# A change to a kernel

A Trainium2 kernel in raw Bass. Each change is traced through the code before it is run; then its result is given, and at the end why.

## The inputs

From the reference program:

~~~python
kernel_name = 'mk_adaln_d2_jaxref_r8_ff32f7'
~~~

The reference program's inputs, by name, type and shape:

~~~text
L0_attn_x: float32 [1, 1024, 512]
L0_attn_Wq: float32 [512, 512]
L0_attn_Wk: float32 [128, 512]
L0_attn_Wv: float32 [128, 512]
L0_attn_Wo: float32 [512, 512]
L0_ffn_gate_w: float32 [512, 8]
L0_ffn_up_w: float32 [512, 1024]
L0_ffn_down_w: float32 [1024, 512]
L0_ffn_fc1_w: float32 [512, 256]
L0_ffn_fc2_w: float32 [256, 512]
L0_ffn_expert_w: float32 [256, 256]
L0_ffn_ln_gamma: float32 [512]
L0_ffn_ln_beta: float32 [512]
L0_c: float32 [1, 512]
L0_wmod: float32 [512, 3072]
L1_attn_w_down: float32 [128, 512]
L1_attn_b_down: float32 [128]
L1_attn_w_up: float32 [512, 128]
L1_attn_b_up: float32 [512]
L1_attn_gate1: float32 []
L1_attn_hy_in_w: float32 [552, 128]
L1_attn_hy_conv_w: float32 [288, 1, 7]
L1_attn_hy_conv_b: float32 [288]
L1_attn_hy_dt_bias: float32 [4]
L1_attn_hy_A_log: float32 [4]
L1_attn_hy_D: float32 [4]
L1_attn_hy_fcD_w: float32 [4, 256]
L1_attn_hy_norm_w: float32 [256]
L1_attn_hy_out_w: float32 [128, 256]
L1_ffn_w1: float32 [1376, 512]
L1_ffn_w3: float32 [1376, 512]
L1_ffn_w2: float32 [512, 1376]
L1_ffn_lora_A1: float32 [16, 512]
L1_ffn_lora_B1: float32 [1376, 16]
L1_ffn_lora_A3: float32 [16, 512]
L1_ffn_lora_B3: float32 [1376, 16]
L1_ffn_lora_A2: float32 [16, 1376]
L1_ffn_lora_B2: float32 [512, 16]
L1_c: float32 [1, 512]
L1_wmod: float32 [512, 3072]
~~~

## The kernel

This version passes the check below. Parts that the changes do not touch are left out, as marked.

~~~python
from contextlib import ExitStack
import concourse.bass as bass
from concourse import mybir
F32 = mybir.dt.float32
F32R = mybir.dt.float32r
I32 = mybir.dt.int32
BF16 = mybir.dt.bfloat16
ALU = mybir.AluOpType
ACT = mybir.ActivationFunctionType
AXX = mybir.AxisListType.X
P = 128
T = 1024
D = 512
NT = T // P
KC = D // P
# ... lines 16 to 20 left out
HID0, LAT, NE = 1024, 256, 8
HC0 = HID0 // P
# ... lines 23 to 30 left out
HT_W, ACT_W, WR_W = 0, 8192, 8192 + 22528
X_B = SB0 + 4 * AR_WORDS
XN_B = X_B + 16384
RAW_B = XN_B + 8192
# ... lines 35 to 39 left out
class Order:
# ... lines 41 to 43 left out
    def add(self, name):
        assert name not in self.at, name
        self.at[name] = (self.n, 0)
        self.n += 1
# ... lines 48 to 51 left out
    def before(self, name, turn=0):
        base, per = self.at[name]
        return base + turn * per if per else base
# ... lines 55 to 59 left out
    def add(self, name, bank=None):
        assert name not in self.at, name
        if bank is None:
            bank = self.next
            self.next = (self.next + 1) % 8
        self.at[name] = (bank, self.count[bank], 0)
        self.count[bank] += 1
# ... lines 67 to 77 left out
    def get(self, name, turn=0):
        b, c, per = self.at[name]
        return b, (c + turn * per if per else c)
MIXER = [("mid", 0, 0), ("in", 0, 0), ("fd", 0, 0), ("ln", 0, 1), ("mid", 0, 1), ("out", 0, 0), ("in", 0, 1),
         ("scale", 0, 0), ("fd", 0, 1), ("in", 1, 0), ("out", 0, 1), ("fd", 1, 0), ("scale", 0, 1), ("in", 1, 1),
         ("lora", 0, 0), ("out", 1, 0), ("fd", 1, 1), ("scale", 1, 0), ("out", 1, 1), ("up", 0, 0), ("scale", 1, 1),
         ("up", 0, 1), ("up", 1, 0), ("up", 1, 1)]
# ... lines 85 to 87 left out
MIXER_DVE = [("fd", 0, 0), ("rows", 0, 0), ("dg", 0, 0), ("scale", 0, 0), ("fd", 0, 1), ("centred", 0, 0),
             ("centred", 0, 1), ("dg", 0, 1), ("fd", 1, 0), ("scale", 0, 1), ("rest", 0, 0), ("merge", 0, 0),
             ("rest", 0, 1), ("dg", 1, 0), ("fd", 1, 1), ("scale", 1, 0), ("dg", 1, 1), ("up", 0, 0), ("scale", 1, 1),
             ("up", 0, 1), ("up", 1, 0), ("up", 1, 1)]
# ... lines 92 to 98 left out
def plan():
    banks, pieces, prods = Banks(), Order(), Order()
    banks.add("mod0", bank=0)
    banks.add("mod0T", bank=1)
    for c in range(KC):
        banks.add(("ln", 0, 0, c), bank=2 + c)
    banks.add(("k", 0), bank=6)
    for c in range(KC):
        banks.add(("ln", 0, 1, c), bank=c)
    for name, b in ((("q", 0, 0), 7), (("k", 1), 4), (("q", 0, 1), 5), (("v", 0), 6), (("v", 1), 7), (("q", 1, 0), 4),
                    (("q", 1, 1), 5), (("q", 2, 0), 6), (("q", 2, 1), 7), (("vT", 0), 4), (("vT", 1), 5),
                    (("q", 3, 0), 6), (("q", 3, 1), 7)):
        banks.add(name, bank=b)
    banks.attn = list(banks.count)
    banks.add("modT")
    for hf in range(2):
        for c in range(KC):
            banks.add(("aT", hf, c))
    def turned(L, hf):
        for c in range(KC):
# ... lines 119 to 124 stand in the diff
        banks.add(("gate", hf))
        for m in range(2):
# ... lines 127 to 137 stand in the diff
        if t == 6:
            turned(2, 0)
    for kind, y, hf in MIXER:
        if kind == "ln":
            turned(2, 1)
        elif kind == "mid":
            banks.add(("mid", hf))
        elif kind == "in":
            for m in range(2):
                banks.add(("xs", y, hf, m))
            for m in range(2):
                banks.add(("z", y, hf, m))
        elif kind == "fd":
            for m in range(2):
                banks.add(("fd", y, hf, m))
        elif kind == "out":
            banks.add(("hout", y, hf))
            banks.add(("ssq", y, hf))
# ... lines 156 to 161 left out
        elif kind == "up":
# ... lines 163 to 165 left out
    for hf in range(2):
# ... lines 167 to 174 left out
    banks.loop([x for j in range(2) for x in
                [("lora", "L", j), ("lora3", "L", j), ("h1", "L", j, 0), ("h3", "L", j, 0),
                 ("h1", "L", j, 1), ("h3", "L", j, 1)]], HC1 // 2 - 1)
    for k in range(W2_AHEAD):
        banks.add(("lora2", k))
    for hf in range(2):
        banks.add(("h1", "E", 0, hf))
        banks.add(("h3", "E", 0, hf))
    for q in range(2):
        for t in range(4):
            banks.add(("down", q, t), bank=4 * q + t)
# ... lines 186 to 188 left out
    for k in range(2):
        pieces.add(("wqkv", k))
    for k in range(2):
        pieces.add(("wo", k))
    pieces.add("fc1")
    pieces.add("gate")
    pieces.add("expert")
    pieces.add("fc2")
    pieces.loop([("up", 0), ("down", 0), ("up", 1), ("down", 1)], HC0 // 2)
    pieces.add("hout")
    pieces.add("wup")
    for c in range(3):
        pieces.add(("w13", c))
    pieces.loop([("w13", "L", 0), ("w13", "L", 1)], HC1 // 2 - 1)
    base = pieces.at[("w13", 0)][0]
    pieces.at[("w13", "even")] = (base + 2, 2)
    pieces.at[("w13", "last")] = (base + HC1 - 1, 0)
    for k in range(W2_PIECES):
        pieces.add(("w2", k))
    prods.loop([("up", j, hf) for j in range(2) for hf in range(2)], HC0 // 2)
    for hf in range(2):
# ... lines 210 to 212 left out
    for hf in range(2):
        prods.add(("g", "E", 0, hf))
    return banks, pieces, prods
def width(i, kh):
    return min(P * (i + 1), 512) if kh == 0 else P * (i - 3)
def score_units():
    units = []
    for i in range(NT):
# ... lines 221 to 226 left out
LATER = next(s for s, (i, _, _, _) in enumerate(SUNITS) if i >= NT // 2)
# ... lines 228 to 265 left out
ROUNDS = NT + 1
def transposed_units():
    units = []
    for r in range(ROUNDS):
        for p in range(4):
            if r <= p:
                units.append((r, p))
            else:
                i = NT - 1 - p
                units.append((i, i) if r == p + 1 else (r - p - 2, i))
    return units
def strip(i):
    return min(i, NT - 1 - i)
def att_slot(i):
    return i if i < 4 else NT + 3 - i
# ... lines 281 to 286 left out
for i in range(NT):
    assert sorted(j for j, k in TUNITS if k == i) == list(range(i + 1))
FIRST_J = [next(j for j, k in TUNITS if k == i) for i in range(NT)]
LAST_J = [[j for j, k in TUNITS if k == i][-1] for i in range(NT)]
DIAG = [[k for k in range(4 * r, 4 * r + 4) if TUNITS[k][0] == TUNITS[k][1]] for r in range(ROUNDS)]
DIAGS_TO = [sum(len(DIAG[q]) for q in range(r + 1)) for r in range(ROUNDS)]
assert DIAGS_TO[-1] == NT
POOL_MASKED = 1
def masks_by_gpsimd(n, r):
    return NT * (n - POOL_MASKED) + DIAGS_TO[r]
def adaln_two_blocks(nc, a, out):
    banks, pieces, prods = plan()
    with ExitStack() as ctx:
# ... lines 300 to 321 left out
        K = 256
        hT = [ar(HT_W, KC, T), ar(HT_W + KC * T, KC, T)]
        x = at("x", [P, NT, D], F32, X_B)
        xnb = at("xnb", [P, 4, D], F32, XN_B)
        raw = at("raw", [P, 2, 1024], F32, RAW_B)
# ... lines 327 to 329 left out
        vtok = at("vtok", [P, NT, P], F32, ACT_B + 81920)
        wkv = at("wkv", [P, KC, 2 * P], F32, ACT_B + 64 * 1024)
        vr = at("vr", [P, NT, 32], F32, ACT_B + 81920 + 4096)
# ... lines 333 to 349 left out
        att = at("att", [P, NT, D], F32, WR_B + 16 * 1024)
# ... lines 351 to 357 left out
        aTr = [ar(ACT_W, KC, T), ar(ACT_W + 16 * K, KC, T)]
        u = [ar(ACT_W, HC0, T), ar(ACT_W + 32 * K, HC0, T)]
# ... lines 360 to 362 left out
        WexT = [ar(ACT_W + 84 * K, 2, LAT), ar(ACT_W + 86 * K, 2, LAT)]
# ... lines 364 to 368 left out
        Wd0 = [ar(WR_W, HC0, D), ar(WR_W + 16 * K, HC0, D)]
        Wf2 = [ar(WR_W + 32 * K, 2, D), ar(WR_W + 36 * K, 2, D)]
# ... lines 371 to 387 left out
        rt = at("rt", [P, NT, D], F32, WR_B + 16 * 1024)
# ... lines 389 to 401 left out
        ident = at("ident", [P, P], F32)
# ... lines 403 to 423 left out
        mxp = at("mxp", [P, 2, G, NT], F32)
        nm = at("nm", [P, G * NT], F32)
        rec = at("rec", [P, 2, G, 4], F32)
        top = at("top", [P, NT, 8], F32)
        s2 = at("s2", [P, NT], F32)
# ... lines 429 to 433 left out
        ps = ctx.enter_context(nc.psum_tensor("ps", [P, 8, 512], F32))
# ... lines 435 to 438 left out
        full_b = [sem(f"bank{b}_full") for b in range(8)]
        read_b = [sem(f"bank{b}_read") for b in range(8)]
        raw_in = [sem(f"raw{s}_loaded") for s in range(2)]
        piece_done, piece_scaled = sem("piece_split"), sem("piece_scaled")
# ... lines 443 to 478 left out
        pr_first, pr_hi, pr_lo = sem("factor_ready"), sem("product_hi_ready"), sem("product_lo_ready")
# ... lines 480 to 492 left out
        def filled(eng, job, turn=0):
            b, n = banks.get(job, turn)
            eng.wait_ge(full_b[b], n + 1)
            return b
        def evacuated(eng, job, turn=0):
            b, n = banks.get(job, turn)
            eng.wait_ge(read_b[b], n + 1)
        def bank_of(eng, job, turn=0):
            b, n = banks.get(job, turn)
            if not (isinstance(n, int) and n == 0):
                eng.wait_ge(read_b[b], n)
            return b
        def piece_slot(name):
            return pieces.at[name][0] % 2
        def raw_loaded(eng, name, turn=0):
            base, per = pieces.at[name]
            eng.wait_ge(raw_in[base % 2], 16 * (base // 2 + 1) + (8 * per * turn if per else 0))
            return base % 2
        def weights(eng, name, turn=0):
            eng.wait_ge(piece_done, pieces.before(name, turn) + 1)
# ... lines 513 to 546 left out
        def _(sp):
            def load_piece(name, src, cols_, turn=0):
                n = pieces.before(name, turn)
                s = piece_slot(name)
                if not (isinstance(n, int) and n < 2):
                    sp.wait_ge(piece_done, n - 1)
                sp.dma_start(raw[:, s, 0:cols_], src).then_inc(raw_in[s], 16)
# ... lines 554 to 558 left out
            sp.dma_start(ident[:, :], a["ident"]).then_inc(ident_in, 16)
# ... lines 560 to 629 left out
            for k in range(2):
                load_piece(("wo", k), a["wo"][:, 1024 * k:1024 * (k + 1)], 1024)
            load_piece("fc1", a["fc1"], 1024)
            load_piece("gate", a["gate"], KC * NE)
            load_piece("expert", a["expert"], 2 * LAT)
            load_piece("fc2", a["fc2"], 1024)
# ... lines 636 to 639 left out
            with sp.Fori(0, HC0 // 2) as i:
                for j in range(2):
                    for kind in ("up", "down"):
                        load_piece((kind, j), a[kind][bass.ds(2 * i + j, 1)].rearrange("o p n -> (o p) n"), D, i)
            filled(sp, ("up", 1, 1), HC0 // 2 - 1)
# ... lines 645 to 647 left out
            filled(sp, ("routed", NT - 1))
# ... lines 649 to 656 left out
            weights(sp, "wup")
# ... lines 658 to 670 left out
            sp.wait_ge(r_ready, NT)
# ... lines 672 to 678 left out
            for t in range(NT):
                evacuated(sp, ("down", t // 4, t % 4))
                sp.dma_start(out[t * P:(t + 1) * P, :], x[:, t, :]).then_inc(out_done, 16)
            sp.wait_ge(out_done, 16 * NT)
        @block.tensor
        def _(pe):
            def mm(outp, lhs, rhs, start, stop):
                return nc.tensor.matmul(outp, lhs, rhs, start=start, stop=stop, skip_group_check=True)
            def mm3(outp, lhs, rhs, start, stop):
                mm(outp, lhs[0], rhs[0], start, False)
                mm(outp, lhs[0], rhs[1], False, False)
                return mm(outp, lhs[1], rhs[0], False, stop)
            def hilo(pair, f):
                return f(pair[0]), f(pair[1])
            def ln_turn(L, hf):
                pe.wait_ge(ln_xn, 8 * L + 4 * hf + 4)
                for c in range(KC):
                    b = bank_of(pe, ("ln", L, hf, c))
                    for t in range(4):
                        last = nc.tensor.transpose(ps[:, b, t * P:(t + 1) * P], xnb[:, t, c * P:(c + 1) * P],
                                                   ident[:, :])
                    last.then_inc(full_b[b], 1)
# ... lines 701 to 714 left out
            b = bank_of(pe, "mod0")
# ... lines 716 to 720 left out
            last.then_inc(full_b[b], 1)
            evacuated(pe, "mod0")
            pe.wait_ge(ident_in, 16)
            b = bank_of(pe, "mod0T")
            for k in range(2):
                last = nc.tensor.transpose(ps[:, b, k * P:(k + 1) * P], full[:, 0, k * P:(k + 1) * P], ident[:, :])
            last.then_inc(full_b[b], 1)
            ln_turn(0, 0)
            def project(name, hf, w, fresh=False, chunks=range(KC)):
                b = bank_of(pe, name) if chunks[0] == 0 else banks.get(name)[0]
                for kc in chunks:
                    if fresh:
                        evacuated(pe, ("ln", 0, hf, kc))
                    last = mm(ps[:, b, :], w[:, kc, :], h0T[:, kc, tok[hf]], kc == 0, kc == KC - 1)
                if chunks[-1] == KC - 1:
                    last.then_inc(full_b[b], 1)
# ... lines 737 to 742 left out
            def values_turn(hf):
                evacuated(pe, ("v", hf))
                b = bank_of(pe, ("vT", hf))
                for t in range(4):
                    last = nc.tensor.transpose(ps[:, b, tl(t)], full[:, hf, tl(t)], ident[:, :])
                last.then_inc(full_b[b], 1)
# ... lines 749 to 756 left out
            def s_unit(h, s):
# ... lines 758 to 760 left out
                before = slots_before(h, s)
                if before >= 2:
                    pe.wait_ge(s_read, before - 1)
# ... lines 764 to 773 left out
            def max_turn(h):
                pe.wait_ge(s_read, slots_before(h, NS) - 1)
                pe.wait_ge(nm_ready, h + 1)
                nc.tensor.transpose(ps[0:32, 0, 0:P], nm[:, :], ident[:, :]).then_inc(s_full, 1)
# ... lines 778 to 810 left out
            def ctx_turn(n, at):
                for b in range(2):
                    pe.wait_ge(s_read, at + b - 1)
                    pe.wait_ge(o_copied, 2 * n + b + 1)
                    for g in range(G):
                        last = nc.tensor.transpose(ps[:, 2 * b, tl(g)], ot[:, b, tl(g)], ident[:, :])
# ... lines 817 to 871 left out
            b = bank_of(pe, "modT")
            nc.tensor.transpose(ps[:, b, 0:40], full[0:40, 1, 0:P], ident[0:40, 0:40]).then_inc(full_b[b], 1)
            pe.wait_ge(s_read, ctx_at(NKV - 1) + 2)
            for hf in range(2):
                for c in range(KC):
                    b = bank_of(pe, ("aT", hf, c))
                    for t in range(4):
                        last = nc.tensor.transpose(ps[:, b, tl(t)], att[:, att_slot(4 * hf + t), c * P:(c + 1) * P], ident[:, :])
                    last.then_inc(full_b[b], 1)
            weights(pe, ("wo", 1))
            for t in range(NT):
                b = bank_of(pe, ("wo", t))
                if t == 0:
                    for kc in range(KC):
                        pe.wait_ge(sp_hi, kc + 1)
                        mm(ps[:, b, :], aTr[0][:, kc, tl(t)], Wo[0][:, kc, :], kc == 0, False)
                        mm(ps[:, b, :], aTr[0][:, kc, tl(t)], Wo[1][:, kc, :], False, False)
                    for kc in range(KC):
                        evacuated(pe, ("aT", 0, kc))
                        last = mm(ps[:, b, :], aTr[1][:, kc, tl(t)], Wo[0][:, kc, :], False, kc == KC - 1)
                    last.then_inc(full_b[b], 1)
                    continue
                if t == 4:
                    for c in range(KC):
                        evacuated(pe, ("aT", 1, c))
                for kc in range(KC):
# ... lines 898 to 903 stand in the diff
                weights(pe, "gate")
                b = bank_of(pe, ("gate", hf))
                first_after_ln(1, hf, ps[0:NE, b, :], Wg).then_inc(full_b[b], 1)
                for m in range(2):
                    b = bank_of(pe, ("fc1", hf, m))
                    for kc in range(KC):
                        last = mm3(ps[:, b, :], hilo(Wf1, lambda w: w[:, m, kc, :]),
                                   hilo(hT, lambda h: h[:, kc, tok[hf]]), kc == 0, kc == KC - 1)
# ... lines 912 to 924 stand in the diff
            for t in range(NT):
                last = nc.tensor.transpose(ps[:, b, NE * t:NE * t + NE], lg[:, tl(t)], ident[0:NE, 0:NE])
            last.then_inc(full_b[b], 1)
            with pe.Fori(0, HC0 // 2) as i:
                for j in range(2):
                    weights(pe, ("up", j), i)
                    for hf in range(2):
                        b = bank_of(pe, ("up", j, hf), i)
                        for kc in range(KC):
# ... lines 934 to 962 stand in the diff
                               kc == 0, kc == 1)
                last.then_inc(full_b[b], 1)
                if t == 6:
                    ln_turn(2, 0)
            def lora(name, c, turn=0):
                for which, (kind, o) in enumerate((("lora", 0), ("lora3", HC1 * P))):
                    b = bank_of(pe, (kind, *name), turn)
                    for kc in range(KC):
                        last = mm(ps[:, b, kc * P:(kc + 1) * P],
                                  Ast[:, 512 * which + kc * P:512 * which + (kc + 1) * P],
                                  Bst[:, bass.ds(o + c * P, P)], True, True)
                    last.then_inc(full_b[b], 1)
            for kind, y, hf in MIXER:
                src = midf if y == 0 else hof
                if kind == "ln":
                    ln_turn(2, 1)
                elif kind == "mid":
                    pe.wait_ge(mixw_in, 48)
                    b = bank_of(pe, ("mid", hf))
                    for kc in range(KC):
                        evacuated(pe, ("ln", 2, hf, kc))
                        last = mm(ps[:, b, :], Wdn[:, kc, :], h2T[:, kc, tok[hf]], kc == 0, kc == KC - 1)
                    last.then_inc(full_b[b], 1)
                elif kind == "in":
                    if y == 0:
                        evacuated(pe, ("mid", hf))
                    else:
                        pe.wait_ge(ho_ready, hf + 1)
                    for job, m0 in (("xs", 2), ("z", 0)):
                        for m in range(2):
                            b = bank_of(pe, (job, y, hf, m))
                            mm(ps[:, b, :], Whi[:, m0 + m, :], src[:, tok[hf]], True, True).then_inc(full_b[b], 1)
                elif kind == "fd":
                    for m in range(2):
                        evacuated(pe, ("xs", y, hf, m))
                    for m in range(2):
                        b = bank_of(pe, ("fd", y, hf, m))
                        for kc in range(2):
                            last = mm(ps[:, b, :], Wfd[:, kc, m, :], xs[:, kc, tok[hf]], kc == 0, kc == 1)
                        last.then_inc(full_b[b], 1)
                elif kind == "out":
                    weights(pe, "hout")
                    b = bank_of(pe, ("hout", y, hf))
# ... lines 1006 to 1008 left out
                    last.then_inc(full_b[b], 1)
                    pe.wait_ge(sq_ready, 4 * y + 2 * hf + 2)
                    b = bank_of(pe, ("ssq", y, hf))
# ... lines 1012 to 1014 left out
                    last.then_inc(full_b[b], 1)
                elif kind == "scale":
                    pe.wait_ge(dg_ready, 2 * y + hf + 1)
                    b = bank_of(pe, ("rbc", y, hf))
                    mm(ps[:, b, :], ones[:, :], dg[:, :, :].rearrange("p t n -> p (t n)"), True, True)\
                        .then_inc(full_b[b], 1)
# ... lines 1021 to 1024 left out
                elif kind == "up":
                    weights(pe, "wup")
                    pe.wait_ge(ho_ready, 2 + y + 1)
                    for t in (4 * y + 2 * hf, 4 * y + 2 * hf + 1):
                        b = bank_of(pe, ("wup", t))
                        mm(ps[:, b, :], hof[:, tl(t)], Wuo[:, :], True, True).then_inc(full_b[b], 1)
            def gated(name, piece, slot, halves=(0, 1), turn=0, fresh=False, whiches=(0, 1)):
                weights(pe, piece, turn)
                for hf in halves:
                    for which in whiches:
                        kind = ("h1", "h3")[which]
                        b = bank_of(pe, (kind, *name, hf), turn)
                        if fresh and which == 0:
                            first_after_ln(3, hf, ps[:, b, :], [w[:, 0, :, :] for w in W13[slot]]).then_inc(full_b[b], 1)
                            continue
                        for kc in range(KC):
                            last = mm3(ps[:, b, :], hilo(W13[slot], lambda w: w[:, which, kc, :]),
                                       hilo(hT, lambda h: h[:, kc, tok[hf]]), kc == 0, kc == KC - 1)
                        last.then_inc(full_b[b], 1)
            def lora2(c):
                b = bank_of(pe, ("lora2", c))
                mm(ps[:, b, :], Ast[:, 1024 + c * P:1024 + (c + 1) * P], Bst[:, 2 * HC1 * P:2 * HC1 * P + D], True, True)\
                    .then_inc(full_b[b], 1)
# ... lines 1048 to 1063 left out
            def down(q, c, t):
                b = bank_of(pe, ("down", q, t)) if c == 0 else banks.get(("down", q, t))[0]
                last = mm3(ps[:, b, :], hilo(gT, lambda h: h[:, c, tl(4 * q + t)]), W2[c], c == 0, c == HC1 - 1)
                if c == HC1 - 1:
                    last.then_inc(full_b[b], 1)
            for k in range(W2_AHEAD, W2_AHEAD + 4):
                lora2(k)
            for q in range(1):
                for c in range(HC1):
                    if W2_AHEAD + 4 + c < HC1:
                        lora2(W2_AHEAD + 4 + c)
                    if c in (0, HC1 - 1):
                        pe.wait_ge(pr_lo, 2 * HC0 + 2 * (HC1 - 1 if c == 0 else HC1))
                    weights(pe, ("w2", c // 2))
                    for t in range(4):
                        down(0, c, t)
            for t in range(4):
                for c in range(HC1):
                    down(1, c, t)
        @block.scalar
        def _(act):
# ... lines 1085 to 1097 left out
            def split_hi(job, dst):
                b = filled(act, job)
                A(dst, ps[:, b, :], ACT.Copy).then_inc(sp_hi, 1)
# ... lines 1101 to 1108 left out
            def sort_queries(k):
                s = raw_loaded(act, ("wqkv", k))
                for c in range(2):
                    ins = A(wq[:, 2 * k + c, :].rearrange("p (n g d) -> p g n d", n=NKV, g=G),
                            raw[:, s, c * D:(c + 1) * D].rearrange("p (g n d) -> p g n d", g=G, n=NKV),
                            ACT.Copy).then_inc(wq_sorted, 1)
                act.wait_ge(wq_sorted, 2 * k + 2)
                nc.scalar.sem_inc(piece_done, 1)
# ... lines 1117 to 1119 left out
            def queries_out(c, hf):
                b = filled(act, ("q", c, hf))
                A(qraw[c - 1][:, tok[hf]], ps[:, b, :], ACT.Copy).then_inc(read_b[b], 1)
                evacuated(act, ("q", c, hf))
                nc.scalar.sem_inc(q_raw, 1)
# ... lines 1125 to 1130 left out
            evacuated(act, "mod0T")
# ... lines 1132 to 1151 left out
                queries_out(3, hf)
            def copy_ctx(n):
                act.wait_ge(pv_done, n * ROUNDS + ROUNDS)
                if n:
                    act.wait_ge(s_full, ctx_at(n - 1) + 2)
                for b in range(2):
                    A(ot[:, b, :], ps[:, 6 + b, :], ACT.Copy).then_inc(o_copied, 1)
            def head_body(n):
                for k in range(NTU):
                    if k == 2 and n:
                        copy_ctx(n - 1)
                    act.wait_ge(t_full, n * NTU + k + 1)
                    if k >= PRING or n:
                        act.wait_ge(pv_done, n * ROUNDS + (k - PRING) // 4 + 1)
                    A(pr[:, k % PRING, :], ps[:, 4 + k % 2, :], ACT.Exp, scale=float(DH) ** -0.5).then_inc(exp_done, 1)
            for n in range(NKV):
                head_body(n)
            copy_ctx(NKV - 1)
# ... lines 1170 to 1184 stand in the diff
                b = filled(act, name, i)
                A(full[:, s, :], ps[:, b, :], ACT.Relu).then_inc(pr_first, 1)
                evacuated(act, name, i)
                A(u[0][:, bass.ds(2 * i + j, 1), tok[hf]].rearrange("p o n -> p (o n)"), xnb[:, s, :], ACT.Copy)\
                    .then_inc(pr_hi, 1)
            def down_hi(i, j):
                s = raw_loaded(act, ("down", j), i)
                A(Wd0[0][:, bass.ds(2 * i + j, 1), :].rearrange("p o n -> p (o n)"), raw[:, s, 0:D], ACT.Copy)\
                    .then_inc(dn_hi, 1)
            def up_turn(i, more):
                for j in range(2):
                    if j == 0:
                        down_hi(i, 1)
                    elif more:
                        down_hi(i + 1, 0)
                    for hf in range(2):
                        relu_unit(i, j, hf)
            ln_split(act, 1, 1)
            down_hi(0, 0)
# ... lines 1204 to 1212 stand in the diff
                    for c in range(KC):
                        ln_second(0, c)
                if t >= 2:
                    act.wait_ge(y_var, t - 1)
                b = filled(act, ("routed", t))
                A(full[:, t % 2, :], ps[:, b, :], ACT.Copy, scale=s2[:, t:t + 1]).then_inc(read_b[b], 1)
            def load_table(kind, k):
                A(unused[:, k:k + 1], eps[:, :], kind)
            def w13_hi(piece, slot, job, turn=0):
                evacuated(act, job, turn)
                A(W13[slot][0][:, :, :, :].rearrange("p a c n -> p (a c n)"), raw[:, piece_slot(piece), :], ACT.Copy)\
                    .then_inc(w_hi, 1)
            def squares(y, hf):
                for m in range(2):
                    act.wait_ge(yz_ready, 4 * y + 2 * hf + m + 1)
                    if y == 1:
                        filled(act, ("ssq", 0, hf))
# ... lines 1230 to 1232 left out
            for kind, y, hf in MIXER_ACT:
# ... lines 1234 to 1255 left out
                elif kind == "out":
# ... lines 1257 to 1262 left out
                    evacuated(act, ("hout", y, hf))
                    nc.scalar.sem_inc(hor_ready, 1)
# ... lines 1265 to 1269 left out
                    nc.scalar.sem_inc(read_b[b], 1)
# ... lines 1271 to 1283 left out
            def gate_hi(i, name, c, hf):
                s = prods.at[("g", *name, hf)][0] % 2
                evacuated(act, ("h3", *name, hf), i)
# ... lines 1287 to 1309 left out
            def w2_hi(c):
                act.wait_ge(w2_scaled, c + 1)
                A(W2[c][0], raw[:, piece_slot(("w2", c // 2)), D * (c % 2):D * (c % 2) + D], ACT.Copy).then_inc(w_hi, 1)
# ... lines 1313 to 1321 left out
        def _(dve):
# ... lines 1323 to 1338 left out
            def ln_norm(L, hf, tiles=range(4)):
                dve.wait_ge(ln_rstd, 2 * L + hf + 1)
                if 2 * L + hf:
                    before = divmod(2 * L + hf - 1, 2)
                    if before[0] in SPLIT_LNS:
                        ln_split(dve, *before)
                    else:
                        filled(dve, ("ln", *before, KC - 1))
# ... lines 1347 to 1349 left out
            def ln_full(L, hf):
# ... lines 1351 to 1361 left out
                for c in range(1, KC, 2):
                    evacuated(dve, ("ln", L, hf, c))
                    V.tensor_tensor(hT[1][:, c, tok[hf]], turned_chunk(L, hf, c), hT[0][:, c, tok[hf]].bitcast(F32),
                                    ALU.subtract).then_inc(ln_lo_v, 1)
            def split_lo(order_n, job, hi, dst):
                dve.wait_ge(sp_hi, order_n + 1)
                b = banks.get(job)[0]
                V.tensor_tensor(dst, ps[:, b, :], hi.bitcast(F32), ALU.subtract).then_inc(read_b[b], 1)
# ... lines 1370 to 1388 left out
            def first_modulation():
                dve.wait_ge(ident_in, 16)
                V.tensor_copy(identb[:, :], ident[:, :]).then_inc(k_ones, 1)
# ... lines 1392 to 1402 left out
            def rope_end(n):
                evacuated(dve, ("q", 0, n // 2) if n % 2 else ("k", n // 2))
# ... lines 1405 to 1496 left out
            dve.wait_ge(maxp_init, 1)
            def swap_queries(c):
                dve.wait_ge(q_raw, 2 * c)
                for half in range(2):
                    V.stream_shuffle(qsw[c - 1][:, tok[half]], qraw[c - 1][:, tok[half]], swap).then_inc(sw_done, 1)
            for s in range(NS):
                s_unit(0, s)
                if s in (8, 14):
                    swap_queries(1 + (8, 14).index(s))
            evacuated(dve, ("vT", 1))
            maxima(0)
            for s in range(AHEAD):
                s_unit(1, s)
            swap_queries(3)
            for n in range(NKV - 1):
                head_body(n, True, n < NKV - 2, n > 0)
            dve.wait_ge(ga_in, 16)
# ... lines 1514 to 1535 stand in the diff
                if t % 4 == 3:
                    evacuated(dve, ("wo", t))
                    ln_stat(t // 4, 3)
                    ln_finish(1, t // 4)
                if t == 3:
                    dve.wait_ge(lpart_out, 48)
                    ln_norm(1, 0)
                if t == 5:
                    ln_full(1, 0)
            ln_norm(1, 1)
# ... lines 1546 to 1556 stand in the diff
            ins.then_inc(read_b[b], 1)
            evacuated(dve, "gateT")
            V.tensor_tensor(s2[:, :], top[:, :, 0], top[:, :, 1], ALU.add).then_inc(s_top, 1)
            dve.wait_ge(ffbc_in, 48)
            link(floor_gate(gb0[:, :], gb0t[:, :]))
            link(V.tensor_tensor(bb[:, :], bb[:, :], gb0[:, :], ALU.mult))
            V.tensor_tensor(gg[:, :], gg[:, :], gb0[:, :], ALU.mult).then_inc(gg_ready, 1)
            with dve.Fori(0, HC0 // 2) as i:
                for j in range(2):
                    for hf in range(2):
                        name = ("up", j, hf)
                        k = prods.before(name, i)
                        s = prods.at[name][0] % 2
                        dve.wait_ge(pr_first, k + 1)
                        b = banks.at[name][0]
                        V.tensor_tensor(xnb[:, s, :], ps[:, b, :], full[:, s, :], ALU.mult).then_inc(read_b[b], 1)
                        dve.wait_ge(pr_hi, k + 1)
                        c = bass.ds(2 * i + j, 1)
# ... lines 1575 to 1583 stand in the diff
                link(V.tensor_scalar(yb[:, s, :], yb[:, s, :], ymv[:, s, 0:1], yrs[:, s, :], ALU.subtract, ALU.mult))
                link(V.tensor_tensor(yb[:, s, :], yb[:, s, :], gg[:, :], ALU.mult))
                dve.wait_ge(bb_added, t + 1)
                V.tensor_tensor(x[:, t, :], x[:, t, :], yb[:, s, :], ALU.add).then_inc(x_mlp, 1)
            dve.wait_ge(gg_ready, 1)
            for t in range(NT + 1):
                if t < NT:
                    s = t % 2
                    evacuated(dve, ("routed", t))
                    b = filled(dve, ("shared", t))
                    if t >= 2:
                        dve.wait_ge(x_mlp, t - 1)
                    V.tensor_tensor(yb[:, s, :], ps[:, b, :], full[:, s, :], ALU.add).then_inc(read_b[b], 1)
                    evacuated(dve, ("shared", t))
                    link(V.bn_stats(yst[:, s, :], yb[:, s, :]))
                    link(V.bn_aggr(ymv[:, s, :], yst[:, s, :]))
                    V.tensor_scalar(yve[:, s, :], ymv[:, s, 1:2], EPS, None, ALU.add).then_inc(y_var, 1)
                if t:
# ... lines 1602 to 1611 left out
            dve.wait_ge(x_mlp, NT)
# ... lines 1613 to 1615 left out
            def merge(piece, jobs, turn=0):
                s = raw_loaded(dve, piece, turn)
                for which, job in enumerate(jobs):
                    b = filled(dve, job, turn)
                    r = raw[:, s, 512 * which:512 * which + 512]
# ... lines 1621 to 1629 left out
            for kind, y, hf in MIXER_DVE:
# ... lines 1631 to 1641 left out
                elif kind == "fd":
                    for m in range(2):
# ... lines 1644 to 1649 left out
                        evacuated(dve, ("z", y, hf, m))
                        evacuated(dve, ("fd", y, hf, m))
# ... lines 1652 to 1656 left out
                elif kind == "dg":
# ... lines 1658 to 1660 left out
                    V.tensor_tensor(dg[:, :, :], ident[:, :].unsqueeze(1).to_broadcast([P, 4, P]),
                                    hrs[:, :].unsqueeze(2).to_broadcast([P, 4, P]), ALU.mult).then_inc(dg_ready, 1)
                elif kind == "scale":
# ... lines 1664 to 1666 left out
                    if y == 0:
                        V.tensor_tensor(o, ps[:, b, :], hor[:, tok[hf]], ALU.mult).then_inc(ho_ready, 1)
                        dve.wait_ge(ho_ready, hf + 1)
                        nc.vector.sem_inc(read_b[b], 1)
                    else:
                        filled(dve, ("z", 1, hf, 1))
                        V.tensor_tensor(o, ps[:, b, :], hor[:, tok[hf]], ALU.mult).then_inc(read_b[b], 1)
                        evacuated(dve, ("rbc", y, hf))
# ... lines 1675 to 1679 left out
                elif kind == "up":
                    for t in (4 * y + 2 * hf, 4 * y + 2 * hf + 1):
                        add_x(("wup", t), t, x[:, t, :])
                        if t % 4:
                            evacuated(dve, ("wup", t - 1))
                            ln_stat(y, t % 4 - 1)
                    if hf:
                        evacuated(dve, ("wup", t))
# ... lines 1688 to 1697 left out
            def gate_unit(i, name, c, halves=(0, 1)):
                for hf in halves:
                    pn = ("g", *name, hf)
                    k = prods.before(pn, i)
                    s = prods.at[pn][0] % 2
                    evacuated(dve, ("h1", *name, hf), i)
# ... lines 1704 to 1706 left out
                    V.tensor_tensor(gT[1][:, bass.ds(c, 1), tok[hf]].rearrange("p o n -> p (o n)"), xnb[:, s, :],
                                    gT[0][:, bass.ds(c, 1), tok[hf]].rearrange("p o n -> p (o n)").bitcast(F32),
                                    ALU.subtract).then_inc(pr_lo, 1)
# ... lines 1710 to 1721 left out
            def merge2(c):
                s = raw_loaded(dve, ("w2", c // 2))
                b = filled(dve, ("lora2", c))
                r = raw[:, s, D * (c % 2):D * (c % 2) + D]
                V.scalar_tensor_tensor(out=r, in0=ps[:, b, :], scalar=2.0, in1=r, op0=ALU.mult, op1=ALU.add)\
                    .then_inc(read_b[b], 1)
                evacuated(dve, ("lora2", c))
# ... lines 1729 to 1734 left out
            for q in range(2):
                for t in range(4):
                    add_x(("down", q, t), 4 * q + t, x[:, 4 * q + t, :])
        @block.gpsimd
        def _(pool):
# ... lines 1740 to 1744 left out
            def split(name, n, hi, lo, turn=0, loaded=False, last=True, at=0):
                s = piece_slot(name)
                if not loaded:
                    base, per = pieces.at[name]
                    wait_before(raw_in[s], 16 * (base // 2 + 1) + (8 * per * turn if per else 0))
                r = raw[:, s, at:at + n]
                link(tscopy(hi, r))
                ins = nc.gpsimd.tensor_tensor(lo, r, hi.bitcast(F32), ALU.subtract)
                if last:
                    ins.then_inc(piece_done, 1)
            count = nc.gpsimd.alloc_register("count_waited_for")
            def wait_before(sem_, value):
                if isinstance(value, int):
# ... lines 1758 to 1770 left out
            def ln_lo_(L, hf):
                for c in range(0, KC, 2):
                    evacuated(pool, ("ln", L, hf, c))
                    nc.gpsimd.tensor_tensor(hT[1][:, c, tok[hf]], turned_chunk(L, hf, c), hT[0][:, c, tok[hf]].bitcast(F32),
                                            ALU.subtract).then_inc(ln_lo_g, 1)
# ... lines 1776 to 1849 left out
            evacuated(pool, ("vT", 0))
            evacuated(pool, ("vT", 1))
# ... lines 1852 to 1859 left out
            pool.wait_ge(lraw_in, 16)
            link(tscopy(lpart[:, 0, :], lraw[:, :]))
            link(nc.gpsimd.tensor_tensor(lraw[:, :], lraw[:, :], lpart[:, 0, :], ALU.subtract))
            link(tscopy(lpart[:, 1, :], lraw[:, :]))
            nc.gpsimd.tensor_tensor(lpart[:, 2, :], lraw[:, :], lpart[:, 1, :], ALU.subtract).then_inc(lpart_ready, 1)
            for n in range(2, NKV):
                head_pool(n)
            for j in range(KC):
                k, half = divmod(j, 2)
                if j == 0:
                    pool.wait_ge(ga_ready, 1)
                    pool.wait_ge(q_out, 48)
                if half == 0:
                    raw_loaded(pool, ("wo", k))
                r = raw[:, piece_slot(("wo", k)), D * half:D * half + D]
                link(nc.gpsimd.tensor_tensor(r, r, gabc[:, :], ALU.mult))
                split(("wo", k), D, Wo[0][:, j, :], Wo[1][:, j, :], loaded=True, last=half == 1, at=D * half)
# ... lines 1877 to 1908 stand in the diff
            for t in range(NT):
                nc.gpsimd.tensor_tensor(x[:, t, :], x[:, t, :], bb[:, :], ALU.add).then_inc(bb_added, 1)
                pool.wait_ge(y_var, t + 1)
                nc.gpsimd.tensor_tensor(yrs[:, t % 2, :], yve[:, t % 2, :], mh[:, 0:1], ALU.pow).then_inc(y_rstd, 1)
                if t == 4:
                    rstd(2, 0)
            rstd(2, 1)
            def rest(t):
                pool.wait_ge(rn_ready, t + 1)
                nc.gpsimd.tensor_tensor(x[:, t, :], x[:, t, :], Bbc[:, :], ALU.add).then_inc(xb_ready, 1)
            def w13_lo(slot, name, k):
                pool.wait_ge(w_hi, k + 1)
                nc.gpsimd.tensor_tensor(W13[slot][1].rearrange("p a b c -> p (a b c)"), raw[:, piece_slot(name), :],
                                        W13[slot][0].rearrange("p a b c -> p (a b c)").bitcast(F32),
                                        ALU.subtract).then_inc(piece_done, 1)
            raw_loaded(pool, "hout")
            s = piece_slot("hout")
            for k in range(2):
                ins = nc.gpsimd.tensor_scalar(Who[:, k, :], raw[:, s, P * k:P * k + P], cols[:, C_NW + k:C_NW + k + 1], 0.0,
# ... lines 1928 to 1930 left out
            ins.then_inc(piece_done, 1)
            for kind, y, hf in MIXER_POOL:
# ... lines 1933 to 1941 left out
                elif kind == "wup":
                    raw_loaded(pool, "wup")
                    pool.wait_ge(rows_ready, 1)
                    nc.gpsimd.tensor_tensor(Wuo[:, :], raw[:, piece_slot("wup"), 0:D], t36[:, :], ALU.mult)\
                        .then_inc(piece_done, 1)
# ... lines 1947 to 1952 left out
            ln_lo_(3, 0)
            ln_lo_(3, 1)
# ... lines 1955 to 1958 left out
            for c in range(HC1):
                pool.wait_ge(w_hi, HC1 + c + 1)
                ins = nc.gpsimd.tensor_tensor(W2[c][1], raw[:, piece_slot(("w2", c // 2)), D * (c % 2):D * (c % 2) + D],
                                              W2[c][0].bitcast(F32), ALU.subtract)
                if c % 2 or c == HC1 - 1:
                    ins.then_inc(piece_done, 1)
# ... lines 1965 to 1977 left out
def _layout(np, i):
# ... lines 1979 to 1986 left out
    d["wo"] = chunks(g("L0_attn_Wo").T)
    d["cos"], d["sin"] = _rope(np)
    d["ident"] = np.eye(P, dtype=np.float32)
# ... lines 1990 to 2005 left out
    d["fc1"] = c(outchunks(g("L0_ffn_fc1_w")).transpose(1, 0, 2)).reshape(P, -1)
    d["gate"] = chunks(g("L0_ffn_gate_w"))
    d["expert"] = chunks(g("L0_ffn_expert_w"))
    d["fc2"] = chunks(g("L0_ffn_fc2_w"))
    d["up"] = outchunks(g("L0_ffn_up_w"))
    d["down"] = g("L0_ffn_down_w").reshape(HC0, P, D)
# ... lines 2012 to 2044 left out
~~~

## The check

Each version is built for the chip and then run in the instruction-level simulator with its race detector on. The run must end, and the outputs must be finite and agree with the reference within bounds. A version can fail by a data race, a semaphore race, a deadlock, NaN or inf, wrong values, a read of memory that it has not written, or a refusal by the build. The simulator fills memory that was never written with NaN and refuses most reads of bytes that still belong to an earlier tile.

## Change 1, to the kernel above

~~~diff
--- before.py
+++ after.py
@@ -119,6 +119,8 @@
             banks.add(("ln", L, hf, c))
     for t in range(NT):
         banks.add(("wo", t))
+        if t == 1:
+            banks.add("expertT")
         if t == 5:
             turned(1, 0)
     for hf in range(2):
@@ -127,11 +129,10 @@
             banks.add(("fc1", hf, m))
         if hf == 0:
             turned(1, 1)
-            banks.add("expertT")
+            for kc in range(2):
+                banks.add(("routed_w", kc))
     banks.add("gateT")
     banks.loop([("up", j, hf) for j in range(2) for hf in range(2)], HC0 // 2)
-    for kc in range(2):
-        banks.add(("routed_w", kc))
     for t in range(NT):
         banks.add(("shared", t))
         banks.add(("routed", t))
@@ -898,6 +899,14 @@
                     last = mm3(ps[:, b, :], hilo(aTr, lambda h: h[:, kc, tl(t)]), hilo(Wo, lambda w: w[:, kc, :]),
                                kc == 0, kc == KC - 1)
                 last.then_inc(full_b[b], 1)
+                if t == 1:
+                    s = raw_loaded(pe, "expert")
+                    b = bank_of(pe, "expertT")
+                    for m in range(2):
+                        for kc in range(2):
+                            last = nc.tensor.transpose(ps[:, b, LAT * m + P * kc:LAT * m + P * kc + P],
+                                                       raw[:, s, LAT * kc + P * m:LAT * kc + P * m + P], ident[:, :])
+                    last.then_inc(full_b[b], 1)
                 if t == 5:
                     ln_turn(1, 0)
             for hf in range(2):
@@ -912,13 +921,14 @@
                     last.then_inc(full_b[b], 1)
                 if hf == 0:
                     ln_turn(1, 1)
-                    s = raw_loaded(pe, "expert")
-                    b = bank_of(pe, "expertT")
-                    for m in range(2):
-                        for kc in range(2):
-                            last = nc.tensor.transpose(ps[:, b, LAT * m + P * kc:LAT * m + P * kc + P],
-                                                       raw[:, s, LAT * kc + P * m:LAT * kc + P * m + P], ident[:, :])
-                    last.then_inc(full_b[b], 1)
+                    evacuated(pe, "expertT")
+                    weights(pe, "fc2")
+                    for kc in range(2):
+                        b = bank_of(pe, ("routed_w", kc))
+                        for m in range(2):
+                            last = mm3(ps[:, b, :], hilo(WexT, lambda w: w[:, m, kc * P:(kc + 1) * P]),
+                                       hilo(Wf2, lambda w: w[:, m, :]), m == 0, m == 1)
+                        last.then_inc(full_b[b], 1)
             evacuated(pe, ("gate", 0))
             evacuated(pe, ("gate", 1))
             b = bank_of(pe, "gateT")
@@ -934,29 +944,24 @@
                             last = mm3(ps[:, b, :], hilo(Wup[j], lambda w: w[:, kc, :]),
                                        hilo(hT, lambda h: h[:, kc, tok[hf]]), kc == 0, kc == KC - 1)
                         last.then_inc(full_b[b], 1)
-            evacuated(pe, "expertT")
-            weights(pe, "fc2")
-            for kc in range(2):
-                b = bank_of(pe, ("routed_w", kc))
-                for m in range(2):
-                    last = mm3(ps[:, b, :], hilo(WexT, lambda w: w[:, m, kc * P:(kc + 1) * P]), hilo(Wf2, lambda w: w[:, m, :]),
-                               m == 0, m == 1)
-                last.then_inc(full_b[b], 1)
-            for hf in range(2):
-                for m in range(2):
-                    evacuated(pe, ("fc1", hf, m))
-            pe.wait_ge(pr_lo, 2 * HC0)
+            pe.wait_ge(pr_lo, 2 * HC0 - 2)
             for t in range(NT):
                 if t == 0:
-                    weights(pe, ("down", 1), HC0 // 2 - 1)
+                    weights(pe, ("down", 0), HC0 // 2 - 1)
                 b = bank_of(pe, ("shared", t))
                 for kc in range(HC0):
+                    if t == 0 and kc == HC0 - 1:
+                        weights(pe, ("down", 1), HC0 // 2 - 1)
+                        pe.wait_ge(pr_lo, 2 * HC0)
                     last = mm3(ps[:, b, :], hilo(u, lambda h: h[:, kc, tl(t)]), hilo(Wd0, lambda w: w[:, kc, :]),
                                kc == 0, kc == HC0 - 1)
                 last.then_inc(full_b[b], 1)
                 if t == 0:
                     for kc in range(2):
                         evacuated(pe, ("routed_w", kc))
+                if t % 4 == 0:
+                    for m in range(2):
+                        evacuated(pe, ("fc1", t // 4, m))
                 b = bank_of(pe, ("routed", t))
                 for kc in range(2):
                     last = mm3(ps[:, b, :], hilo(lat, lambda h: h[:, kc, tl(t)]), hilo(Wf2, lambda w: w[:, kc, :]),
@@ -1170,15 +1175,19 @@
             for hf in range(2):
                 for c in range(KC):
                     split_hi(("aT", hf, c), aTr[0][:, c, tok[hf]])
+            split_hi("expertT", WexT[0].rearrange("p a b -> p (a b)"))
             evacuated(act, "modT")
             for hf in range(2):
                 for c in range(KC):
                     ln_full_hi(1, hf, c, modc[:, 8 + c:9 + c], modc[:, 4 + c:5 + c])
+                if hf:
+                    filled(act, ("routed_w", 1))
+                    for kc in range(2):
+                        split_hi(("routed_w", kc), Wf2[0][:, kc, :])
                 b = filled(act, ("gate", hf))
                 A(lg[:, tok[hf]], ps[0:NE, b, :], ACT.Copy).then_inc(read_b[b], 1)
                 for m in range(2):
                     split_hi(("fc1", hf, m), lat[0][:, m, tok[hf]])
-            split_hi("expertT", WexT[0].rearrange("p a b -> p (a b)"))
             def relu_unit(i, j, hf):
                 name = ("up", j, hf)
                 s = prods.at[name][0] % 2
@@ -1204,9 +1213,6 @@
             with act.Fori(0, HC0 // 2 - 1) as i:
                 up_turn(i, True)
             up_turn(HC0 // 2 - 1, False)
-            filled(act, ("routed_w", 1))
-            for kc in range(2):
-                split_hi(("routed_w", kc), Wf2[0][:, kc, :])
             act.wait_ge(s_top, 1)
             for t in range(NT):
                 if t == NT - 1:
@@ -1514,22 +1520,25 @@
             floor_gate(gabc[:, :], gtmp[:, :]).then_inc(ga_ready, 1)
             head_body(NKV - 1, False, False, True)
             ctx_norm(NKV - 1)
+            for c in range(KC):
+                split_lo(c, ("aT", 0, c), aTr[0][:, c, tok[0]], aTr[1][:, c, tok[0]])
             b = filled(dve, "modT")
             link(V.tensor_copy(modc[:, :], ps[:, b, 0:40]))
             for c0 in (8, 20):
                 link(V.tensor_scalar(modc[:, c0:c0 + 4], modc[:, c0:c0 + 4], 1.0, None, ALU.add))
             V.tensor_scalar(modc[:, 32:36], modc[:, 32:36], 1.0, None, ALU.add).then_inc(read_b[b], 1)
-            n = 0
-            for hf in range(2):
-                for c in range(KC):
-                    split_lo(n, ("aT", hf, c), aTr[0][:, c, tok[hf]], aTr[1][:, c, tok[hf]])
-                    n += 1
+            for c in range(KC):
+                split_lo(KC + c, ("aT", 1, c), aTr[0][:, c, tok[1]], aTr[1][:, c, tok[1]])
+            n = 2 * KC
             def add_x(job, t, other):
                 b = filled(dve, job)
                 V.tensor_tensor(x[:, t, :], ps[:, b, :], other, ALU.add).then_inc(read_b[b], 1)
                 return job
             for t in range(NT):
                 add_x(("wo", t), t, x[:, t, :])
+                if t == 1:
+                    split_lo(n, "expertT", *(w.rearrange("p a b -> p (a b)") for w in WexT))
+                    n += 1
                 if t % 4:
                     evacuated(dve, ("wo", t - 1))
                     ln_stat(t // 4, t % 4 - 1)
@@ -1546,11 +1555,12 @@
             for hf in range(2):
                 if hf:
                     ln_full(1, 1)
+                    for kc in range(2):
+                        split_lo(n, ("routed_w", kc), Wf2[0][:, kc, :], Wf2[1][:, kc, :])
+                        n += 1
                 for m in range(2):
                     split_lo(n, ("fc1", hf, m), lat[0][:, m, tok[hf]], lat[1][:, m, tok[hf]])
                     n += 1
-            split_lo(n, "expertT", *(w.rearrange("p a b -> p (a b)") for w in WexT))
-            n += 1
             b = filled(dve, "gateT")
             for t in range(NT):
                 ins = V.max(top[:, t, :], ps[:, b, NE * t:NE * t + NE])
@@ -1575,9 +1585,6 @@
                         V.tensor_tensor(u[1][:, c, tok[hf]].rearrange("p o n -> p (o n)"), xnb[:, s, :],
                                         u[0][:, c, tok[hf]].rearrange("p o n -> p (o n)").bitcast(F32),
                                         ALU.subtract).then_inc(pr_lo, 1)
-            for kc in range(2):
-                split_lo(n, ("routed_w", kc), Wf2[0][:, kc, :], Wf2[1][:, kc, :])
-                n += 1
             def mlp_norm(t):
                 s = t % 2
                 dve.wait_ge(y_rstd, t + 1)
@@ -1877,32 +1884,36 @@
             split("fc1", 1024, Wf1[0].rearrange("p a b c -> p (a b c)"), Wf1[1].rearrange("p a b c -> p (a b c)"))
             pool.wait_ge(s_read, ctx_at(NKV - 1) + 2)
             split("gate", KC * NE, Wg[0].rearrange("p a b -> p (a b)"), Wg[1].rearrange("p a b -> p (a b)"))
+            filled(pool, "expertT")
+            pool.wait_ge(piece_done, pieces.before("expert"))
+            nc.gpsimd.sem_inc(piece_done, 1)
             rstd(1, 0)
             ln_lo_(1, 0)
+            filled(pool, ("wo", NT - 1))
+            split("fc2", 1024, Wf2[0].rearrange("p a b -> p (a b)"), Wf2[1].rearrange("p a b -> p (a b)"))
             rstd(1, 1)
-            ln_lo_(1, 1)
-            filled(pool, "expertT")
-            nc.gpsimd.sem_inc(piece_done, 1)
-            def up_pieces(turn, j):
-                c = 2 * turn + j
-                if not (isinstance(turn, int) and turn == 0):
-                    filled(pool, ("up", j, 1), turn - 1)
+            def up_split(turn, j):
                 split(("up", j), D, Wup[j][0].rearrange("p a b -> p (a b)"), Wup[j][1].rearrange("p a b -> p (a b)"),
                       turn)
-                if isinstance(turn, int) and turn == 0:
-                    filled(pool, ("fc1", 1, 1))
+            def down_lo(turn, j):
+                c = 2 * turn + j
                 pool.wait_ge(dn_hi, c + 1)
                 nc.gpsimd.tensor_tensor(Wd0[1][:, bass.ds(c, 1), :].rearrange("p o n -> p (o n)"),
                                         raw[:, piece_slot(("down", j)), 0:D],
                                         Wd0[0][:, bass.ds(c, 1), :].rearrange("p o n -> p (o n)").bitcast(F32),
                                         ALU.subtract).then_inc(piece_done, 1)
-            split("fc2", 1024, Wf2[0].rearrange("p a b -> p (a b)"), Wf2[1].rearrange("p a b -> p (a b)"))
-            for j in range(2):
-                up_pieces(0, j)
+            up_split(0, 0)
+            ln_lo_(1, 1)
+            filled(pool, ("fc1", 1, 1))
+            down_lo(0, 0)
+            up_split(0, 1)
+            down_lo(0, 1)
             with pool.Fori(0, HC0 // 2 - 1) as i:
                 chain.enter(i, 2)
                 for j in range(2):
-                    up_pieces(i + 1, j)
+                    filled(pool, ("up", j, 1), i)
+                    up_split(i + 1, j)
+                    down_lo(i + 1, j)
             chain.leave(HC0 // 2 - 1)
             pool.wait_ge(gg_ready, 1)
             pool.wait_ge(ln_xn, 16)
~~~

### Trace

1. The diff, hunk by hunk.
- plan, first two hunks: bank job "expertT" moves to after ("wo",1); ("routed_w",0..1) move to after turned(1,1), ahead of the "up" loop.
- PE: the expertT transposes move into the wo loop at t == 1. The routed_w matmuls (read WexT, Wf2) move into hf == 0. The waits before shared/routed become finer (pr_lo, down pieces, fc1).
- ACT: split_hi of expertT moves to after aT; split_hi of routed_w into Wf2[0] moves into hf == 1 (sp_hi).
- DVE: the modT copy moves between the aT halves; split_lo of expertT and routed_w move (n, read_b).
- Pool: the expert increment of piece_done and the fc2 split move earlier; up_pieces is cut into up_split and down_lo; a new `wait_ge(piece_done, ...)`.

2. Banks. `banks.loop` now follows two more jobs, so its first bank shifts by 2. Let modT hold bank B. aT takes B+1..B+8; wo0 B+1, wo1 B+2, expertT B+3, wo2..wo5 B+4..B+7, ln(1,0) B..B+3, wo6 B+4, wo7 B+5, gate0 B+6, fc1(0) B+7 and B, ln(1,1) B+1..B+4, routed_w B+5 and B+6, gate1 B+7, fc1(1) B and B+1, gateT B+2. The body of `Banks.loop` is left out. The job count before ("shared",0) is unchanged, so later plain jobs keep their banks if the loop advances the cursor alike. PE issues in plan order.

3. sp_hi against n. ACT order: aT 1..8, expertT 9, fc1(0) 10 and 11, routed_w 12 and 13, fc1(1) 14 and 15. DVE: aT n = 0..7, expertT n = 8, fc1(0) 9 and 10, routed_w 11 and 12, fc1(1) 13 and 14, each waiting for n+1. The counts pair up. Whether `ln_full_hi` counts on sp_hi is left out; its place between the splits carried no n before either.

4. Deadlock at expertT? PE at t == 1 needs raw_loaded("expert"). With w = pieces.before(("wo",0)): wo0 w, wo1 w+1, fc1 w+2, gate w+3, expert w+4, fc2 w+5, up0 w+6, down0 w+7. SP loads expert after `piece_done >= n - 1` = w+3, the fc1 split, which Pool does with no printed wait on the wo matmuls. Bank B+3 was aT(0,2), released by DVE early. ACT splits expertT after aT(1,3); DVE after add_x(wo1). Bank B+3 is next wanted by ln(1,0,3), after wo5. No cycle forms.

5. Deadlock at routed_w? PE needs piece_done >= w+6, the fc2 split. Pool reaches it after ln_lo_(1,0) and filled(wo7), both ahead of PE's position. PE's ln_turn(1,1) precedes it and needs ln_xn from ln_norm(1,1), which needs rstd(1,1). Pool does the fc2 split, then rstd(1,1), so PE passes both. Banks B+5 (wo7) and B+6 (gate0) are released by DVE and by ACT in hf == 0. ACT in hf == 1 runs ln_full_hi, then waits for routed_w 1. Gate1 needs ln(1,1) split, with ln_lo_(1,1) behind up_split(0,0); up0 loads at piece_done >= w+5, already met. Bank B+7 (fc1(0,0)) is released before ln_full(1,1). The chain ends.

6. piece_done at expert. `pool.wait_ge(piece_done, pieces.before("expert"))` waits for w+4, the gate split's increment, before `sem_inc` makes w+5. The standalone increment follows completion of the gate split, and `filled(pool, "expertT")` shows the raw slot was read. SP's fc2 load waits for w+4 (gate's slot), up0 for w+5 (expert's slot). Order of increments: fc2, up0, down0, up1, down1, as in pieces. The later ones are attached to Pool instructions separated by links or waits, and each reads only its own partitions.

7. Wf2 placement. Wf2 starts at WR_W + 32K words, 32 KiB to 36 KiB and 36 KiB to 40 KiB of the WR area. `att` is at WR_B + 16 KiB with 8×512×4 = 16 KiB, so it ends at 32 KiB. The placements of Wo, Wg, Wf1, Wup and lat are left out. The old fc2 split came after ln_lo_(1,1); the new one has `filled(pool, ("wo", NT - 1))`, which covers all PE reads of Wo and aTr. If Wf1 or Wg shared those bytes the old order would also have written them before fc1(1) and gate(1) read them, since the old split waited only for expertT. The in-place rewrite of Wf2[0] is behind `filled(act, ("routed_w", 1))`; Wf2[1] is written by DVE after sp_hi 12, which follows that wait. The routed matmuls wait `evacuated(pe, ("routed_w", kc))`.

8. WexT placement. WexT is at ACT_W + 84K and 86K words, bytes 86016 to 90112 of the ACT area. `vtok` is at ACT_B + 81920, 4096 bytes; `vr` at 86016 with 8×32×4 = 1024 bytes. So WexT[0] overlaps vr, if ACT_B is the start of ACT_W. Is vr still read when ACT writes WexT[0]? The write follows filled("expertT"), which follows PE's `pe.wait_ge(s_read, ctx_at(NKV - 1) + 2)` and all attention matmuls. The Trainium skill (PSUM — Partial Sum Buffer) states that matmuls complete in program order, so PE reads of attention buffers are over. Other tenants of those bytes are left out.

9. up_split(0,0) earlier. It now runs before ln_lo_(1,1), after filled(wo7) and rstd(1,1). The old up0 split came after filled(expertT) at its old place, that is after gate0, fc1(0) and ln_turn(1,1) on PE. That ordering is gone. A conflict needs Wup[0] to share bytes with Wf1 or Wg, which hf == 1 still read after the old split, or with xnb, which has its own region. Sharing with Wo is closed by filled(wo7). The same holds for the fc2 split. `down_lo(0, 0)` keeps `filled(pool, ("fc1", 1, 1))`. ACT's `down_hi(0, 0)` follows split_hi(fc1(1,1)), which waits for the same fill.

10. Loop on Pool. Turn i+1 waits filled(up j,1, i) before rewriting Wup[j], as before: i = 0 waits turn 0, i = 2 waits turn 2. Two links per trip, matching `chain.enter(i, 2)`.

11. pr_lo. Each unit adds 1: 4 per turn, 16 in all for HC0 = 8. Chunk c, half hf gives count 2c+hf+1. `2 * HC0 - 2` = 14 covers chunks 0..6 in both halves; kc = 7 at t = 0 waits for 16. u[0] was written before each pr_lo through pr_hi. weights(down0, turn 3) covers Wd0 chunks up to 6; chunk 7 waits down1 turn 3. Wd0[0] is covered through dn_hi. Whether pr_lo is incremented earlier is settled by the old constant 2*HC0. The DVE increments are in queue order.

12. lat. routed t = 0 waits fc1(0,m), t = 4 waits fc1(1,m); tile t reads half t//4. On banks B+7 and B the fc1(0,m) counts were passed long before through the bank waits of gate1 and fc1(1,0). The read_b increments on one bank are each separated by a fill.

13. modT on DVE. The copy now follows four split_lo calls. aT(1,3) reuses bank B and waits for it; PE has filled aT(0,*) and modT by then. ACT blocks at split_hi(aT(1,3)) only until DVE releases bank B, which needs sp_hi 4 alone. ACT reads modc after `evacuated(act, "modT")`.

14. Weighing. No printed line gives a fault: counts pair, no wait cycle, moved writes have closing waits. The riskiest new accesses are the early write of WexT[0] over vr's bytes, closed by filled("expertT") behind the s_read wait, and the early fc2 and up0 splits, closed by `filled(pool, ("wo", NT - 1))`. Unprinted placements leave a data race possible. The version is expected to pass.

Verdict before the run: it passes the check (chance of passing: 66 in 100).

### Result

The version passed the check.

## Why change 1 passed

A near version failed with a semaphore race:

~~~text
SemaphoreRace: Pool (I-7556) increments semaphore 118:piece_split from 6 to 7 and is not ordered after SP (I-372)'s wait for it >= 6, which can be met by Pool (I-7554) (incremented it to 6) and also by this update: on hardware the wait may pass after either.
~~~

From that version to this one:

~~~diff
--- before.py
+++ after.py
@@ -1886,4 +1886,5 @@
             split("gate", KC * NE, Wg[0].rearrange("p a b -> p (a b)"), Wg[1].rearrange("p a b -> p (a b)"))
             filled(pool, "expertT")
+            pool.wait_ge(piece_done, pieces.before("expert"))
             nc.gpsimd.sem_inc(piece_done, 1)
             rstd(1, 0)
~~~

The weak point is `nc.gpsimd.sem_inc(piece_done, 1)` for "expert", now with only `filled(pool, "expertT")` between it and the gate split. The printed pieces give gate 5, expert 6 and fc2 7. SP's fc2 load waits for `n - 1` = 6 and writes raw slot 1, which the gate split's subtract reads.

The message's wait for >= 6 is likely that load. I-7554 is likely the gate subtract, and I-7556 is likely the `sem_inc`.

The rule, from the message and the repair: a wait that two increments can meet is a race if the later one is ordered neither after that wait nor after the earlier increment. The Trainium skill (PSUM — Partial Sum Buffer) agrees on the mechanism: an increment on a sequencer-only instruction can fire before earlier engine work completes. If `sem_inc` is such an instruction, fc2 could overwrite slot 1 while the subtract is still reading it (not run on a chip).

`pool.wait_ge(piece_done, pieces.before("expert"))` waits for 6, so the step to 7 follows the subtract's completion.

The original kernel needed no such line. PE ran `weights(pe, "gate")`, a wait for 6, before the expertT transposes, so `filled(pool, "expertT")` implied that count. With the transposes moved to `t == 1`, the fill guarantees only 5, through SP's wait before the expert load.

The trace in hindsight. Step 6 decided it: w = 2, so w+4 = 6 and w+5 = 7, matching the message. It did not name the lost cover, `weights(pe, "gate")`. Step 14 ranked the WexT write and the early splits as riskiest and left this increment out.

Steps 2 (`Banks.loop`), 3 (`ln_full_hi`), 7 to 9 (placements of Wo, Wf1, Wg, Wup, lat, and ACT_B) and 10 (`chain`) rested on left-out lines. The pass settles those doubts for the simulator's race detector, not for the chip.

To carry over. When a job moves earlier and a standalone `sem_inc` on a counting semaphore moves with it, check whether the wait in front of it still implies that the previous increment has completed. If it does not, and the moved increment is not ordered after the consumer's wait either, the consumer's threshold can be met by the wrong increment.
